# A change to a kernel

A Trainium2 kernel in raw Bass. Each change is traced through the code before it is run; then its result is given, and at the end why.

## The inputs

From the reference program:

~~~python
kernel_name = 'mk_flamingo_gated_d1_seqx_r2_88a314'
~~~

The reference program's inputs, by name, type and shape:

~~~text
x: float32 [4, 2048, 512]
ctx_1024: float32 [4, 128, 512]
g_xattn: float32 [1]
g_ffn: float32 [1]
L0_xattn_Wq: float32 [512, 512]
L0_xattn_bq: float32 [512]
L0_xattn_Wk: float32 [512, 512]
L0_xattn_bk: float32 [512]
L0_xattn_Wv: float32 [512, 512]
L0_xattn_bv: float32 [512]
L0_ffn_Wr: float32 [512, 8]
L0_ffn_br: float32 [8]
L0_ffn_W1: float32 [8, 512, 2048]
L0_ffn_b1: float32 [8, 2048]
L0_ffn_W2: float32 [8, 2048, 512]
L0_ffn_b2: float32 [8, 512]
~~~

## The kernel

This version passes the check below. Parts that the changes do not touch are left out, as marked.

~~~python
from contextlib import ExitStack
import concourse.bass as bass
from concourse import mybir
F32 = mybir.dt.float32
F32R = mybir.dt.float32r
U32 = mybir.dt.uint32
ALU = mybir.AluOpType
ACT = mybir.ActivationFunctionType
AX_X = mybir.AxisListType.X
P = 128
BATCH, SEQ, D = 4, 2048, 512
KEYS = 128
HIDDEN = 2048
EXPERTS = 8
KD = D // P
ROWS = 512
TPB = ROWS // P
BLOCKS = BATCH * SEQ // ROWS
BPS = SEQ // ROWS
TILES = BLOCKS * TPB
TPS = SEQ // P
FC = HIDDEN // P
LEAD = BPS + 1
RING = 4
AHEAD = 3
EPS = 1e-5
NORM = float(D) ** -0.5
BIG = 3.0e38
K_NEWTON = 0.5 ** (1.0 / 3.0)
S_NEWTON = 3.0 * K_NEWTON * K_NEWTON
def gated_block(nc, x, ctx_in, g_xattn, g_ffn, wq, bq, wk, bk, wv, bv, wr, br, w1, b1, w2, b2, ident_in, rank_in, out):
    ctx = ExitStack()
    with ctx:
        def sb(name, shape, dt=F32):
            return ctx.enter_context(nc.sbuf_tensor(name, shape, dt))
        def sem(name):
            return ctx.enter_context(nc.semaphore(name))
        x2_dram = nc.dram_tensor("x2_dram", (TILES, P, D), F32, kind="Internal").ap()
        xn2T_dram = nc.dram_tensor("xn2T_dram", (TILES, P, KD, P), F32, kind="Internal").ap()
# ... lines 40 to 50 left out
        h_lo = sb("h_lo", [P, 2, ROWS], F32R)
        m_all = sb("m_all", [P, KD, BATCH * KEYS])
        v_all = sb("v_all", [P, BATCH, D])
        cb_all = sb("cb_all", [P, BATCH * KEYS])
        ident = sb("ident", [P, P])
        wr_sb = sb("wr_sb", [P, KD, EXPERTS])
        br_sb = sb("br_sb", [1, EXPERTS])
# ... lines 58 to 65 left out
        xn = sb("xn", [P, D])
# ... lines 67 to 69 left out
        probs = sb("probs", [P, KEYS])
# ... lines 71 to 87 left out
        def in_w(at, n):
            per = (2 * D + 1) * FC
            flat = w_raw[:].rearrange("p f n -> p (f n)")
            assert (at + 1) * KD * D <= per
            return flat[:, at * KD * D:at * KD * D + KD * n].rearrange("p (k n) -> p k n", k=KD)
        wk_sb, wq_sb, wv_sb, wqT = (in_w(i, D) for i in range(4))
        bqb, ctxT, kT = in_w(4, P), in_w(5, P), in_w(6, P)
        ctx_seq = in_w(7, P).rearrange("p k n -> p (k n)")
        bv_sb = x2_blk[:, 0, :]
        bank = [ctx.enter_context(nc.psum_tensor(f"bank{i}", [P, 512], F32)) for i in range(8)]
        out_bank = bank[0:4]
        h_bank = bank[4:6]
        BESIDE = dict(s=bank[6], pT=bank[6], o=bank[6], xnT=bank[7], xn2T=bank[7], router=bank[7])
        ALONE = dict(s=bank[6], pT=bank[5], o=bank[4], xnT=bank[7], xn2T=bank[3], router=bank[5])
        ident_in_sem, wk_in, wq_in, wv_in, small_in = (sem(n) for n in ("ident_in", "wk_in", "wq_in", "wv_in", "small_in"))
        wqT_mm, wqT_act, wqT_dve, consts_done = (sem(n) for n in ("wqT_mm", "wqT_act", "wqT_dve", "consts_done"))
        ctx_loaded, ctxT_mm, ctxT_done = sem("ctx_loaded"), sem("ctxT_mm"), sem("ctxT_done")
        k_mm, k_done, m_mm, m_done = (sem(n) for n in ("k_mm", "k_done", "m_mm", "m_done"))
        v_mm, v_done, cb_mm, cb_done = (sem(n) for n in ("v_mm", "v_done", "cb_mm", "cb_done"))
        gates_done = sem("gates_done")
        x_loaded = [sem(f"x_loaded{i}") for i in range(4)]
        x2_stored = [sem(f"x2_stored{i}") for i in range(4)]
        xn2T_stored = [sem(f"xn2T_stored{i}") for i in range(2)]
        st_done = [sem(f"st_done{n}") for n in (1, 2)]
        mv_done, lnv_done, yk_done, ysq_done, newton_done, rstd_done = (
            sem(n) for n in ("mv_done", "lnv_done", "yk_done", "ysq_done", "newton_done", "rstd_done"))
        xn_done, xnT_mm, xnT_done = sem("xn_done"), sem("xnT_mm"), sem("xnT_done")
        s_mm, negs_done, s_read, p_done = (sem(n) for n in ("s_mm", "negs_done", "s_read", "p_done"))
        pT_mm, pT_done = sem("pT_mm"), sem("pT_done")
        pinv_done, coef_done, o_mm, x2_done = (sem(n) for n in ("pinv_done", "coef_done", "o_mm", "x2_done"))
        xn2_done, xn2T_mm, xn2T_done, sum_done = (sem(n) for n in ("xn2_done", "xn2T_mm", "xn2T_done", "sum_done"))
        xsum_done, router_mm, logits_done, top_done, reach_done, rank_done, expert_done = (
            sem(n) for n in ("xsum_done", "router_mm", "logits_done", "top_done", "reach_done", "rank_done", "expert_done"))
        w_loaded = [sem(f"w_loaded{f}") for f in range(FC)]
        b2_loaded = sem("b2_loaded")
        w_hi_done, w_lo_done, w_slot_free = sem("w_hi_done"), sem("w_lo_done"), sem("w_slot_free")
        xn2T_loaded, x2_loaded, out_stored = sem("xn2T_loaded"), sem("x2_loaded"), sem("out_stored")
        xhi_done, xlo_done = sem("xhi_done"), sem("xlo_done")
        h_mm, h_bank_free, h_hi_done, h_lo_done = (sem(n) for n in ("h_mm", "h_bank_free", "h_hi_done", "h_lo_done"))
        b2_added, out_mm, out_bank_free = sem("b2_added"), sem("out_mm"), sem("out_bank_free")
        def rows_of(w):
            return w.rearrange("(k p) n -> p k n", p=P)
        def loop(eng, lo, hi):
            return nc.Fori(lo, hi, engines=[eng.engine], hint_back_edge=True)
        def held(eng, v):
            return v if type(v) is int else eng.snap(eng.to_reg(v) if eng.engine == mybir.EngineType.SP else v)
        def wait(eng, s, v):
            if type(v) is not int or v > 0:
                eng.wait_ge(s, v)
        def sequence_of(eng, blk):
            return blk // BPS if type(blk) is int else nc.s_assert_within(eng.snap(blk >> 2), 0, BATCH - 1, skip_runtime_bounds_check_because="the loop ends at a fixed block")
        def parity(eng, blk):
            return at(blk % 2 if type(blk) is int else nc.s_assert_within(eng.snap(blk & 1), 0, 1, skip_runtime_bounds_check_because="the loop ends at a fixed block"), 1)
        def at(start, size):
            return slice(start, start + size) if type(start) is int else bass.ds(start, size)
        block = ctx.enter_context(nc.Block())
        @block.sync
        def _(sp):
            x2_blocks = x2_dram.rearrange("(s t) p n -> s p t n", t=TPB)
            xn2T_blocks = xn2T_dram.rearrange("(s t) p k n -> s p t k n", t=TPB)
            def load_x(m, q):
                sp.dma_start(x_ring[:, q, :], x[m, q]).then_inc(x_loaded[q], 16)
            def store_x2(m, q):
                n = held(sp, 4 * m + q + 1)
                wait(sp, x2_done, n)
                sp.dma_start(x2_dram[n - 1], x_ring[:, q, :]).then_inc(x2_stored[q], 16)
            def store_xn2T(m, q):
                n = held(sp, 4 * m + q + 1)
                wait(sp, xn2T_done, n)
                sp.dma_start(xn2T_dram[n - 1], xn2T_st[:, q % 2]).then_inc(xn2T_stored[q % 2], 16)
            def stores(m, q):
                first = type(m) is int and m == 0
                if q > 0:
                    store_x2(m, q - 1)
                elif not first:
                    store_x2(m - 1, 3)
                if q > 1:
                    store_xn2T(m, q - 2)
                elif not first:
                    store_xn2T(m - 1, q + 2)
            def load_ahead(m, q, last=False):
                if type(m) is int and m == 0 and q == 0:
                    load_x(m, 3)
                elif q == 0 or not last:
                    stored, normed = held(sp, 16 * (m + 1) if q else 16 * m), held(sp, 4 * m + q)
                    wait(sp, x2_stored[(q + 3) % 4], stored)
                    wait(sp, xn2_done, normed)
                    if q == 0:
                        load_x(m, 3)
                    else:
                        load_x(m + 1, q - 1)
            def load_ctx(b):
                wait(sp, ctxT_mm, held(sp, b))
                sp.dma_start(ctx_seq, ctx_in[b]).then_inc(ctx_loaded, 16)
            def load_chunks(e, f0, f1, used):
                for f in range(f0, f1):
# ... lines 184 to 186 left out
                    sp.dma_start(w_raw[:, f, 0:D].rearrange("p (k n) -> p k n", k=KD),
                                 w1[bass.ds(e, 1), :, cols].rearrange("e (k p) n -> p (e k) n", p=P)).then_inc(w_loaded[f], 16)
                    sp.dma_start(w_raw[:, f, D:2 * D], w2[bass.ds(e, 1), cols, :].rearrange("e p n -> p (e n)")).then_inc(w_loaded[f], 16)
                    with nc.allow_non_contiguous_dma(reason="one bias per partition"):
                        sp.dma_start(w_raw[:, f, 2 * D:2 * D + 1],
                                     b1[bass.ds(e, 1), cols].rearrange("e p -> p e")).then_inc(w_loaded[f], 16)
            def load_b2(e, used):
                if used is not None:
                    wait(sp, b2_added, held(sp, used))
                sp.dma_start(b2_cur[:], b2[bass.ds(e, 1), :].rearrange("e n -> (e n)").partition_broadcast(P)).then_inc(b2_loaded, 16)
            def chosen(m):
                wait(sp, expert_done, held(sp, m))
                return sp.value_load(expert[0:1, m:m + 1], min_val=0, max_val=EXPERTS - 1)
# ... lines 200 to 206 left out
            def store_out(s):
                wait(sp, out_bank_free, held(sp, 4 * s + 8))
                sp.dma_start(out[s], x2_blk[:]).then_inc(out_stored, 16)
            def load_x2(s):
# ... lines 211 to 214 left out
                sp.dma_start(x2_blk[:], x2_blocks[s]).then_inc(x2_loaded, 16)
            def ffn_block(s, att=True, last_att=False, switch=False, closing=False):
                if att:
                    stores(s + LEAD, 0)
                if closing:
                    store_x2(BLOCKS - 1, 3)
                    store_xn2T(BLOCKS - 1, 2)
                if not (type(s) is int and s == 0):
                    store_out(s - 1)
                if type(s) is not int or s < BLOCKS - 1:
                    load_xn2T(s + 1)
                load_x2(s)
                if att:
                    load_ahead(s + LEAD, 0, last_att)
                    stores(s + LEAD, 1)
                if closing:
                    store_xn2T(BLOCKS - 1, 3)
                if switch:
                    e = chosen(s + LEAD)
                    load_chunks(e, 0, 4, FC * s)
                if att:
                    load_ahead(s + LEAD, 1, last_att)
                for q in range(2, TPB):
                    if att:
                        stores(s + LEAD, q)
                    if switch:
                        load_chunks(e, 4 * q - 4, 4 * q, FC * s)
                    if att:
                        load_ahead(s + LEAD, q, last_att)
                if switch:
                    load_chunks(e, 12, 16, FC * s)
                    load_b2(e, 4 * s + 4)
            sp.dma_start(ident[:], ident_in).then_inc(ident_in_sem, 16)
            load_ctx(0)
            sp.dma_start(wk_sb, rows_of(wk)).then_inc(wk_in, 16)
            load_x(0, 0)
            with nc.allow_non_contiguous_dma(reason="small vectors, one value per partition"):
                sp.dma_start(bk_sb[:], bk.rearrange("(k p) -> p k", p=P)).then_inc(small_in, 16)
                sp.dma_start(bq_sb[:], bq.rearrange("(k p) -> p k", p=P)).then_inc(small_in, 16)
            sp.dma_start(wq_sb, rows_of(wq)).then_inc(wq_in, 16)
            load_x(0, 1)
            sp.dma_start(bv_sb, bv.partition_broadcast(P)).then_inc(small_in, 16)
            sp.dma_start(gates[:, 0:1], g_xattn.partition_broadcast(P)).then_inc(small_in, 16)
            sp.dma_start(gates[:, 1:2], g_ffn.partition_broadcast(P)).then_inc(small_in, 16)
            sp.dma_start(wr_sb[:], rows_of(wr)).then_inc(small_in, 16)
            sp.dma_start(br_sb[:], br[None, :]).then_inc(small_in, 16)
            sp.dma_start(rank_down[:], rank_in).then_inc(small_in, 16)
            sp.dma_start(wv_sb, rows_of(wv)).then_inc(wv_in, 16)
            load_x(0, 2)
            for q in range(TPB):
                stores(0, q)
                load_ahead(0, q)
                if q == 1:
                    load_ctx(1)
            with loop(sp, 1, BATCH - 1) as m:
                for q in range(TPB):
                    stores(m, q)
                    load_ahead(m, q)
                    if q == 1:
                        load_ctx(m + 1)
            for q in range(TPB):
                stores(BATCH - 1, q)
                load_ahead(BATCH - 1, q)
            stores(LEAD - 1, 0)
            load_xn2T(0)
            load_ahead(LEAD - 1, 0)
            stores(LEAD - 1, 1)
            load_ahead(LEAD - 1, 1)
            e = chosen(LEAD - 1)
            load_chunks(e, 0, 3, None)
            stores(LEAD - 1, 2)
            load_ahead(LEAD - 1, 2)
            load_chunks(e, 3, 6, None)
            stores(LEAD - 1, 3)
            load_ahead(LEAD - 1, 3)
            load_chunks(e, 6, FC, None)
            load_b2(e, None)
            ffn_block(0)
            with loop(sp, 1, 3) as s:
                ffn_block(s)
            ffn_block(3, switch=True)
            with loop(sp, 4, 7) as s:
                ffn_block(s)
            ffn_block(7, switch=True)
            with loop(sp, 8, 10) as s:
                ffn_block(s)
            ffn_block(10, last_att=True)
            ffn_block(11, att=False, switch=True, closing=True)
            with loop(sp, 12, 15) as s:
                ffn_block(s, att=False)
# ... lines 305 to 312 left out
        def _(pe):
            def mm(dst, lhsT, rhs, start, stop):
                return pe.matmul(dst, lhsT, rhs, start=start, stop=stop)
            def transpose_xn(n, bk):
# ... lines 317 to 322 left out
            def scores(n, bk, b, q):
# ... lines 324 to 326 left out
                if q == 0:
                    wait(pe, m_done, held(pe, b + 1))
                for k in range(KD):
                    last = mm(bk["s"][:, 0:KEYS], xnT[:, k, :], m_all[:, k, at(b * KEYS, KEYS)], k == 0, k == KD - 1)
                last.then_inc(s_mm, 1)
            def transpose_p(n, bk, q, m):
                wait(pe, p_done, n)
                if bk is ALONE and q == 2:
                    wait(pe, logits_done, held(pe, m))
                pe.transpose(bk["pT"][:, 0:P], probs[:], ident[:]).then_inc(pT_mm, 1)
            def attend(n, bk, b, q):
                wait(pe, pT_done, n)
                if bk is ALONE:
                    wait(pe, x2_done, held(pe, n - 1))
                if q == 0:
                    wait(pe, v_done, held(pe, b + 1))
                mm(bk["o"][:], pT[:], v_all[:, at(b, 1), :].rearrange("p o n -> p (o n)"), True, True).then_inc(o_mm, 1)
            def transpose_xn2(n, bk, q=0, m=0):
                wait(pe, xn2_done, n)
                if bk is ALONE:
                    wait(pe, xn2T_done, held(pe, n - 1))
                elif q == 1:
                    wait(pe, logits_done, held(pe, m))
                for k in range(KD):
                    last = pe.transpose(bk["xn2T"][:, k * P:(k + 1) * P], xn2[:, k * P:(k + 1) * P], ident[:])
                last.then_inc(xn2T_mm, 1)
            def router(m, bk):
                wait(pe, xsum_done, held(pe, m))
                for k in range(KD):
                    last = mm(bk["router"][0:1, 0:EXPERTS], xsum[:, k:k + 1], wr_sb[:, k, :], k == 0, k == KD - 1)
                last.then_inc(router_mm, 1)
            def slot_parts(m, q, bk):
                o_bk = BESIDE if type(m) is int and m == LEAD - 1 and q == TPB - 1 else bk
                n = held(pe, 4 * m + q + 1)
                b = sequence_of(pe, m)
                def part0():
                    transpose_xn(n, bk)
                def part1():
                    scores(n, bk, b, q)
                def part2():
                    transpose_p(n, bk, q, m)
                    if bk is BESIDE and q == 1:
                        router(m, bk)
                def part3():
                    attend(n, o_bk, b, q)
                def part4():
                    if not (type(m) is int and m == 0 and q == 0):
                        transpose_xn2(held(pe, n - 1), bk, q, m)
                return part0, part1, part2, part3, part4
            def ctx_transpose(b):
                wait(pe, ctx_loaded, held(pe, 16 * b + 16))
                wait(pe, v_done, held(pe, b))
                for k in range(KD):
                    last = pe.transpose(bank[0][:, k * P:(k + 1) * P], ctx_seq[:, k * P:(k + 1) * P], ident[:])
                last.then_inc(ctxT_mm, 1)
            def keys_part(b, h0, h1):
                if h0 == 0:
                    wait(pe, ctxT_done, held(pe, b + 1))
                    wait(pe, cb_done, held(pe, b))
                for h in range(h0, h1):
                    for k in range(KD):
                        last = mm(bank[1][:, h * P:(h + 1) * P], wk_sb[:, k, h * P:(h + 1) * P], ctxT[:, k, :], k == 0, k == KD - 1)
                if h1 == KD:
                    last.then_inc(k_mm, 1)
            def values_part(b, k0, k1):
                for k in range(k0, k1):
                    last = mm(bank[0][:], ctxT[:, k, :], wv_sb[:, k, :], k == 0, k == KD - 1)
                if k1 == KD:
                    last.then_inc(v_mm, 1)
            def folded_part(b, d0, d1):
                if d0 == 0:
                    wait(pe, k_done, held(pe, b + 1))
                    wait(pe, m_done, held(pe, b))
                for d in range(d0, d1):
                    for h in range(KD):
                        last = mm(bank[2][:, d * P:(d + 1) * P], wqT[:, h, d * P:(d + 1) * P], kT[:, h, :], h == 0, h == KD - 1)
                if d1 == KD:
                    last.then_inc(m_mm, 1)
            def bias_scores(b):
                for h in range(KD):
                    last = mm(bank[1][:, 0:KEYS], bqb[:, h, :], kT[:, h, :], h == 0, h == KD - 1)
                last.then_inc(cb_mm, 1)
            def attention_block(m, with_keys):
                units = [lambda: ctx_transpose(m)]
                units += [lambda h=h: keys_part(m, h, h + 1) for h in range(KD)]
                units += [lambda k=k: values_part(m, k, k + 1) for k in range(KD)]
                units += [lambda d=d: folded_part(m, d, d + 1) for d in range(KD)]
                units += [lambda: bias_scores(m)]
                def gap(n):
                    for unit in units[:n] if with_keys else []:
                        unit()
                    del units[:n]
                for q in range(TPB):
                    part0, part1, part2, part3, _ = slot_parts(m, q, ALONE)
                    part0()
                    if not (type(m) is int and m == 0 and q < 2):
                        transpose_xn2(held(pe, 4 * m + q - 1), ALONE)
                    gap(1)
                    part1()
                    gap(2)
                    part2()
                    part3()
                    if q == 1 and not (type(m) is int and m == 0):
                        router(m, ALONE)
                    if q > 1:
                        gap(1)
            def ffn_up(c, f, xs):
                wait(pe, w_lo_done, held(pe, c + 1))
                wait(pe, h_bank_free, held(pe, c + 1))
                dst, slot = h_bank[f % 2][:], f % RING
                for k in range(KD):
                    hi = w_hi[:, slot, k * P:(k + 1) * P]
                    lo = w_lo[:, slot, k * P:(k + 1) * P]
                    mm(dst, hi, xn2T_hi[:, xs, k, :].rearrange("p o n -> p (o n)"), k == 0, False)
                    mm(dst, hi, xn2T_lo[:, xs, k, :].rearrange("p o n -> p (o n)"), False, False)
                    last = mm(dst, lo, xn2T_hi[:, xs, k, :].rearrange("p o n -> p (o n)"), False, k == KD - 1)
                last.then_inc(h_mm, 1)
            def ffn_down(c, f):
                slot = f % RING
                whi, wlo = w_hi[:, slot, D:2 * D], w_lo[:, slot, D:2 * D]
                n = held(pe, c + 1)
                wait(pe, h_hi_done, n)
                for t in range(TPB):
                    if f == 0:
                        wait(pe, out_bank_free, held(pe, 4 * (c // FC) + t + 1 if type(c) is int else (c >> 2) + t + 1))
                    cols = slice(t * P, (t + 1) * P)
                    mm(out_bank[t][:], h_hi[:, f % 2, cols], whi, f == 0, False)
                    mm(out_bank[t][:], h_hi[:, f % 2, cols], wlo, False, False)
                wait(pe, h_lo_done, n)
                for t in range(TPB):
                    last = mm(out_bank[t][:], h_lo[:, f % 2, t * P:(t + 1) * P], whi, False, f == FC - 1)
                    if f == FC - 1 and t < TPB - 1:
                        last.then_inc(out_mm, 1)
                last.then_inc(w_slot_free, 1)
            def ffn_block(s, att=True, closing=False):
                xs = parity(pe, s)
                wait(pe, xlo_done, held(pe, KD * s + KD))
                for f in range(FC):
                    c = FC * s + f
                    if att and f % 4 == 0:
                        parts = slot_parts(s + LEAD, f // 4, BESIDE)
                    ffn_up(c, f, xs)
                    if f > 0:
                        ffn_down(c - 1, f - 1)
                    if att:
                        parts[f % 4]()
                        if f % 4 == 3:
                            parts[4]()
                    if closing and f == 3:
                        transpose_xn2(TILES, BESIDE)
                    if closing and f == 6:
                        wait(pe, xn2T_done, TILES)
                        router(BLOCKS, BESIDE)
                ffn_down(FC * s + FC - 1, FC - 1)
            pe.wait_ge(ident_in_sem, 16)
            ctx_transpose(0)
            pe.wait_ge(wk_in, 16)
            keys_part(0, 0, KD)
            pe.wait_ge(wq_in, 16)
            for h in range(KD):
                for k in range(KD):
                    last = pe.transpose(bank[3 + h][:, k * P:(k + 1) * P], wq_sb[:, k, h * P:(h + 1) * P], ident[:])
                last.then_inc(wqT_mm, 1)
            pe.sem_inc(w_slot_free, RING)
            pe.wait_ge(wqT_act, 2)
            pe.wait_ge(wqT_dve, 2)
            folded_part(0, 0, KD)
            pe.wait_ge(consts_done, 4)
            bias_scores(0)
            pe.wait_ge(wv_in, 16)
            values_part(0, 0, KD)
            attention_block(0, False)
            with loop(pe, 1, BATCH) as m:
                attention_block(m, True)
            attention_block(LEAD - 1, False)
            transpose_xn2(LEAD * TPB - 1, ALONE)
            lead_tiles = LEAD * TPB
            pe.wait_ge(cb_done, BATCH)
            pe.wait_ge(m_done, BATCH)
            pe.wait_ge(v_done, BATCH)
            pe.wait_ge(xn2T_done, lead_tiles - 1)
            pe.wait_ge(pT_done, lead_tiles)
            pe.wait_ge(x2_done, lead_tiles - 1)
            pe.sem_inc(h_bank_free, 2)
            pe.sem_inc(out_bank_free, TPB)
            with loop(pe, 0, BLOCKS - LEAD) as s:
                ffn_block(s)
            ffn_block(BLOCKS - LEAD, att=False, closing=True)
            with loop(pe, BLOCKS - LEAD + 1, BLOCKS) as s:
                ffn_block(s, att=False)
        @block.scalar
        def _(act):
            A = nc.scalar.activation
            def ln_v_of(r):
                wait(act, mv_done, r)
                A(ln_v[:], mean_var[:, :, 1], ACT.Ln, bias=eps_c[:]).then_inc(lnv_done, 1)
            def inverse_roots(r):
                wait(act, lnv_done, r)
                A(y_k[:], ln_v[:], ACT.Exp, bias=lnk_c[:], scale=-0.5).then_inc(yk_done, 1)
                wait(act, yk_done, r)
                A(y_sq[:], y_k[:], ACT.Square).then_inc(ysq_done, 1)
            def exp_scores(n):
                wait(act, s_read, n)
                A(probs[:], neg_s[:], ACT.Exp, bias=neg_max[:], scale=-1.0, accum_out=p_sum[:]).then_inc(p_done, 1)
            def copy_pT(n, bk):
                wait(act, pT_mm, n)
                wait(act, o_mm, held(act, n - 1))
                A(pT[:], bk["pT"][:, 0:P], ACT.Copy).then_inc(pT_done, 1)
# ... lines 535 to 538 left out
            def copy_xn2T(n, q, m, bk):
                wait(act, xn2T_mm, n)
                wait(act, xn2T_stored[q % 2], held(act, 32 * m + 16 * (q // 2)))
                wait(act, sum_done, held(act, n - 2))
                A(xn2T_st[:, q % 2].rearrange("p k n -> p (k n)"), bk["xn2T"][:], ACT.Copy, scale=-1.0).then_inc(xn2T_done, 1)
            def slot_parts(m, q, bk):
                first = type(m) is int and m == 0 and q == 0
                n = held(act, 4 * m + q + 1)
                def part0():
                    copy_xnT(n, bk)
                def part1():
                    r = held(act, n + 1)
                    ln_v_of(r)
                    if bk is BESIDE:
                        exp_scores(n)
                    inverse_roots(r)
                    if bk is ALONE:
                        exp_scores(n)
                def part2():
                    copy_pT(n, bk)
                def part3():
                    if not first:
                        if q > 0:
                            copy_xn2T(held(act, n - 1), q - 1, m, bk)
                        else:
                            copy_xn2T(held(act, n - 1), 3, m - 1, bk)
                return part0, part1, part2, part3
            def copy_ctxT(b):
                wait(act, ctxT_mm, held(act, b + 1))
                A(ctxT.rearrange("p k n -> p (k n)"), bank[0][:], ACT.Copy).then_inc(ctxT_done, 1)
            def copy_folded(b):
                wait(act, m_mm, held(act, b + 1))
                A(m_all[:, :, at(b * KEYS, KEYS)], bank[2][:].rearrange("p (k n) -> p k n", k=KD), ACT.Copy).then_inc(m_done, 1)
            def copy_bias(b):
                wait(act, cb_mm, held(act, b + 1))
                A(cb_all[:, at(b * KEYS, KEYS)], bank[1][:, 0:KEYS], ACT.Copy).then_inc(cb_done, 1)
            def split_hi(c, f, b):
                wait(act, w_loaded[f], held(act, 48 * b + 48))
                wait(act, w_slot_free, held(act, c + 1))
                A(w_hi[:, f % RING, :], w_raw[:, f, 0:2 * D], ACT.Copy).then_inc(w_hi_done, 1)
            def split_xn2T(s, k):
                if k == 0:
                    wait(act, xn2T_loaded, held(act, 16 * s + 16))
                par = parity(act, s)
                A(xn2T_hi[:, par, k, :].rearrange("p o (t n) -> p (o t) n", n=P), xn2T_raw[:, :, k, :], ACT.Copy).then_inc(xhi_done, 1)
            def hidden(c, f):
# ... lines 585 to 587 left out
                A(h_full[:, f % 2, :], h_bank[f % 2][:], ACT.Relu, bias=b1_cur[:, f:f + 1]).then_inc(h_bank_free, 1)
            def ffn_block(s, att=True, last=False, closing=False):
                b = sequence_of(act, s)
                b_next = None if last else sequence_of(act, s + 1)
                for f in range(FC):
                    c = FC * s + f
                    if att and f % 4 == 0:
                        parts = slot_parts(s + LEAD, f // 4, BESIDE)
                    hidden(c, f)
                    if att:
                        parts[f % 4]()
                    if closing and f == 1:
                        ln_v_of(TILES + 2)
                        inverse_roots(TILES + 2)
                    if closing and f == 3:
                        copy_xn2T(TILES, 3, BLOCKS - 1, BESIDE)
                    if f + AHEAD < FC:
                        split_hi(c + AHEAD, f + AHEAD, b)
                    elif not last:
                        split_hi(c + AHEAD, f + AHEAD - FC, b_next)
                    if not last and f >= 8 and f % 2 == 0:
                        split_xn2T(s + 1, (f - 8) // 2)
            copy_ctxT(0)
            act.wait_ge(small_in, 16 * 8)
            A(gates[:], gates[:], ACT.Tanh).then_inc(gates_done, 1)
            for h in (0, 2):
                act.wait_ge(wqT_mm, h + 1)
                A(wqT[:, h, :], bank[3 + h][:], ACT.Copy).then_inc(wqT_act, 1)
            nc.scalar.preload_act_table_set("natural_log_exp_and_others")
            act.wait_ge(consts_done, 3)
            ln_v_of(1)
            inverse_roots(1)
            copy_folded(0)
            copy_bias(0)
            def attention_block(m, with_keys=False, last=False):
                for q in range(TPB):
                    part0, part1, part2, _ = slot_parts(m, q, ALONE)
                    part0()
                    if q > 1:
                        copy_xn2T(held(act, 4 * m + q - 1), q - 2, m, ALONE)
                    elif not (type(m) is int and m == 0):
                        copy_xn2T(held(act, 4 * m + q - 1), q + 2, m - 1, ALONE)
                    if with_keys and q == 0:
                        copy_ctxT(m)
                    part1()
                    part2()
                    if with_keys and q == 3:
                        copy_folded(m)
                        copy_bias(m)
                    if last and q in (1, 2):
                        split_xn2T(0, 2 * q - 2)
                        split_xn2T(0, 2 * q - 1)
            attention_block(0)
            with loop(act, 1, BATCH) as m:
                attention_block(m, with_keys=True)
            attention_block(LEAD - 1, last=True)
            split_hi(0, 0, 0)
            copy_xn2T(LEAD * TPB - 1, 2, LEAD - 1, ALONE)
            for f in range(1, AHEAD):
                split_hi(f, f, 0)
            with loop(act, 0, BLOCKS - LEAD) as s:
                ffn_block(s)
            ffn_block(BLOCKS - LEAD, att=False, closing=True)
            with loop(act, BLOCKS - LEAD + 1, BLOCKS - 1) as s:
                ffn_block(s, att=False)
            ffn_block(BLOCKS - 1, att=False, last=True)
        @block.vector
        def _(dve):
            V = nc.vector
            def ln_stats(n, w, src):
                V.bn_stats(stats[w][:], src).then_inc(st_done[w], 1)
            def ln_aggregate(w, last):
                agg = V.bn_aggr(mean_var[:, w, :], stats[w][:])
                if last:
                    agg.then_inc(mv_done, 1)
# ... lines 663 to 670 left out
            def ln_apply(w, src, dst, done):
                V.tensor_scalar(dst, src, mean_var[:, w, 0:1], neg_rstd[:, w:w + 1], ALU.subtract, ALU.mult).then_inc(done, 1)
            def output(n, q, bk):
# ... lines 674 to 678 left out
                ln_stats(n, 1, x_ring[:, q, :])
            def slot_parts(m, q, bk, last_tile=False):
                first = type(m) is int and m == 0 and q == 0
                n = held(dve, 4 * m + q + 1)
# ... lines 683 to 692 left out
                def part0():
                    if not last_tile:
                        wait(dve, x_loaded[next_q], held(dve, 16 * (m + 1) if q < 3 else 16 * (m + 2)))
                        ln_stats(held(dve, n + 1), 0, x_ring[:, next_q, :])
                    if bk is BESIDE:
                        sums()
                    if not first:
                        output(held(dve, n - 1), prev_q, bk)
                    if bk is ALONE and q == 2 and not (type(m) is int and m == 0):
                        choose_expert(m, bk)
                def part1():
                    if not first:
                        wait(dve, st_done[1], held(dve, n - 1))
                    if not last_tile:
                        wait(dve, st_done[0], held(dve, n + 1))
                    if q == 0:
                        wait(dve, cb_done, held(dve, b + 1))
                    wait(dve, p_done, held(dve, n - 1))
                    wait(dve, s_mm, n)
                    V.scalar_tensor_tensor(out=neg_s[:], in0=bk["s"][:, 0:KEYS], scalar=-1.0, in1=cb_all[:, keys],
                                           op0=ALU.mult, op1=ALU.subtract).then_inc(negs_done, 1)
                    if not first:
                        ln_aggregate(1, last_tile)
                    if not last_tile:
                        ln_aggregate(0, True)
                    wait(dve, negs_done, n)
                    V.tensor_reduce(neg_max[:], neg_s[:], AX_X, ALU.min).then_inc(s_read, 1)
                    if bk is ALONE:
                        sums()
# ... lines 722 to 725 left out
                def part2():
                    ln_rstd(held(dve, n + 1))
                    if bk is BESIDE:
                        normed_x2()
                    if not last_tile:
                        wait(dve, xnT_mm, n)
                        ln_apply(0, x_ring[:, next_q, :], xn[:], xn_done)
                    if bk is ALONE:
                        normed_x2()
                    wait(dve, p_done, n)
                    V.reciprocal(p_inv[:], p_sum[:]).then_inc(pinv_done, 1)
                    wait(dve, pinv_done, n)
                    V.tensor_scalar(coef[:], p_inv[:], gate_x[:], NORM, ALU.mult, ALU.mult).then_inc(coef_done, 1)
                    if bk is BESIDE and q == 1:
                        choose_expert(m, bk)
                return part0, part1, part2
            def add_bk(b):
                wait(dve, k_mm, held(dve, b + 1))
                V.tensor_tensor(kT, bank[1][:].rearrange("p (k n) -> p k n", k=KD),
                                bk_sb[:].rearrange("p (k o) -> p k o", o=1).to_broadcast([P, KD, P]), ALU.add).then_inc(k_done, 1)
            def add_bv(b):
                wait(dve, v_mm, held(dve, b + 1))
                V.tensor_tensor(v_all[:, at(b, 1), :].rearrange("p o n -> p (o n)"), bank[0][:], bv_sb, ALU.add).then_inc(v_done, 1)
            def token_sums(n, q, m):
                wait(dve, xn2T_done, n)
                in_seq = m % BPS if type(m) is int else nc.s_assert_within(dve.snap(m & (BPS - 1)), 0, BPS - 1, skip_runtime_bounds_check_because="the loop ends at a fixed block")
                col = at(in_seq * TPB + q, 1)
                V.reduce_sum(tok_sums[:, :, col], xn2T_st[:, q % 2], AX_X).then_inc(sum_done, 1)
            def sum_sequence(m):
                wait(dve, sum_done, held(dve, 4 * m))
                V.reduce_sum(xsum[:], tok_sums[:], AX_X).then_inc(xsum_done, 1)
            def choose_expert(m, bk):
                mv = held(dve, m)
                wait(dve, router_mm, mv)
                V.scalar_tensor_tensor(out=logits[:], in0=bk["router"][0:1, 0:EXPERTS], scalar=1.0 / SEQ, in1=br_sb[:],
                                       op0=ALU.mult, op1=ALU.add).then_inc(logits_done, 1)
# ... lines 762 to 774 left out
            def split_xn2T(s, k):
                wait(dve, xhi_done, held(dve, KD * s + k + 1))
                par = parity(dve, s)
                V.tensor_tensor(xn2T_lo[:, par, k, :].rearrange("p o (t n) -> p (o t) n", n=P), xn2T_raw[:, :, k, :],
                                xn2T_hi[:, par, k, :].rearrange("p o (t n) -> p (o t) n", n=P).bitcast(F32),
                                ALU.subtract).then_inc(xlo_done, 1)
            def add_b2(s, t):
                if t == 0:
                    wait(dve, x2_loaded, held(dve, 16 * s + 16))
                    wait(dve, b2_loaded, held(dve, 16 * (s // BPS + 1) if type(s) is int else 16 * ((s >> 2) + 1)))
                V.scalar_tensor_tensor(out=x2_blk[:, t, :], in0=b2_cur[:], scalar=gate_f[:], in1=x2_blk[:, t, :],
                                       op0=ALU.mult, op1=ALU.add).then_inc(b2_added, 1)
            def finish(s, t):
                if t < TPB - 1:
                    wait(dve, out_mm, held(dve, (TPB - 1) * s + t + 1))
                else:
                    wait(dve, w_slot_free, held(dve, RING + FC * s + FC))
                V.scalar_tensor_tensor(out=x2_blk[:, t, :], in0=out_bank[t][:], scalar=gate_f[:], in1=x2_blk[:, t, :],
                                       op0=ALU.mult, op1=ALU.add).then_inc(out_bank_free, 1)
            def ffn_block(s, att=True, last_att=False, last=False, closing=False):
                for f in range(FC):
                    c = FC * s + f
                    if att and f % 4 == 0:
                        parts = slot_parts(s + LEAD, f // 4, BESIDE, last_att and f == 12)
                    hidden_lo(c, f)
                    if att and f % 4 < 3:
                        parts[f % 4]()
                    if closing and f == 0:
                        output(TILES, 3, BESIDE)
                    if closing and f == 1:
                        wait(dve, st_done[1], TILES)
                        token_sums(TILES - 1, 2, BLOCKS - 1)
                        ln_aggregate(1, True)
                    if closing and f == 3:
                        wait(dve, xn2T_mm, TILES - 1)
                        ln_rstd(TILES + 2)
                        ln_apply(1, x_ring[:, 3, :], xn2[:], xn2_done)
                    if closing and f == 5:
                        token_sums(TILES, 3, BLOCKS - 1)
                        sum_sequence(BLOCKS)
                    if closing and f == 6:
                        choose_expert(BLOCKS, BESIDE)
                    if not last and f >= 8 and f % 2 == 0:
                        split_xn2T(s + 1, (f - 8) // 2)
                    if f >= 8 and f % 2 == 1:
                        add_b2(s, (f - 9) // 2)
                wait(dve, b2_added, held(dve, TPB * s + TPB))
                for t in range(TPB):
                    finish(s, t)
            V.memset(eps_c[:], EPS).then_inc(consts_done, 1)
            V.memset(lnk_c[:], LN_K).then_inc(consts_done, 1)
            V.memset(tok_sums[:], 0.0)
            V.memset(mean_var[:], 1.0).then_inc(consts_done, 1)
            dve.wait_ge(consts_done, 3)
            dve.wait_ge(x_loaded[0], 16)
            ln_stats(1, 0, x_ring[:, 0, :])
            dve.wait_ge(st_done[0], 1)
            ln_aggregate(0, True)
            dve.wait_ge(small_in, 16 * 8)
            add_bk(0)
            V.tensor_copy(bqb, bq_sb[:].rearrange("p (k o) -> p k o", o=1).to_broadcast([P, KD, P])).then_inc(consts_done, 1)
            for h in (1, 3):
                dve.wait_ge(wqT_mm, h + 1)
                V.tensor_copy(wqT[:, h, :], bank[3 + h][:]).then_inc(wqT_dve, 1)
            dve.wait_ge(gates_done, 1)
            V.tensor_copy(gate_x[:], gates[:, 0:1])
            V.tensor_copy(gate_f[:], gates[:, 1:2]).then_inc(consts_done, 1)
            ln_rstd(1)
            ln_apply(0, x_ring[:, 0, :], xn[:], xn_done)
            add_bv(0)
            dve.wait_ge(consts_done, 5)
            for q in range(TPB):
                for part in slot_parts(0, q, ALONE):
                    part()
            with loop(dve, 1, BATCH) as m:
                for q in range(TPB):
                    if q == 2:
                        add_bk(m)
                    if q == 3:
                        add_bv(m)
                    for part in slot_parts(m, q, ALONE):
                        part()
            for q in range(TPB):
                for part in slot_parts(LEAD - 1, q, ALONE):
                    part()
            with loop(dve, 0, BLOCKS - LEAD - 1) as s:
                ffn_block(s)
            ffn_block(BLOCKS - LEAD - 1, last_att=True)
            ffn_block(BLOCKS - LEAD, att=False, closing=True)
            with loop(dve, BLOCKS - LEAD + 1, BLOCKS - 1) as s:
                ffn_block(s, att=False)
            ffn_block(BLOCKS - 1, att=False, last=True)
        @block.gpsimd
        def _(pool):
            for k in range(KD):
                pool.wait_ge(xhi_done, k + 1)
                nc.gpsimd.tensor_tensor(xn2T_lo[:, 0, k, :].rearrange("p (t n) -> p t n", n=P), xn2T_raw[:, :, k, :],
                                        xn2T_hi[:, 0, k, :].rearrange("p (t n) -> p t n", n=P).bitcast(F32),
                                        ALU.subtract).then_inc(xlo_done, 1)
            with loop(pool, 0, BLOCKS) as s:
                for f in range(FC):
                    wait(pool, w_hi_done, held(pool, FC * s + f + 1))
# ... lines 877 to 879 left out
LN_K = -0.23104906018664842
_INS = ["x", "ctx_1024", "g_xattn", "g_ffn", "L0_xattn_Wq", "L0_xattn_bq", "L0_xattn_Wk", "L0_xattn_bk",
        "L0_xattn_Wv", "L0_xattn_bv", "L0_ffn_Wr", "L0_ffn_br", "L0_ffn_W1", "L0_ffn_b1", "L0_ffn_W2", "L0_ffn_b2"]
def kernel(**inputs):
    import numpy as np
    import concourse.bacc as bacc
    from concourse.bass_utils import run_bass_kernel_spmd
    nc = bacc.Bacc("TRN2", target_bir_lowering=False, num_devices=1)
    arrays, args = {}, []
    for name in _INS:
# ... lines 890 to 893 left out
        args.append(nc.dram_tensor(f"in_{name}", a.shape, mybir.dt.from_np(a.dtype), kind="ExternalInput").ap())
    arrays["identity"] = np.eye(P, dtype=np.float32)
    args.append(nc.dram_tensor("identity", (P, P), F32, kind="ExternalInput").ap())
    arrays["rank_down"] = np.arange(EXPERTS, 0, -1, dtype=np.float32)[None, :]
    args.append(nc.dram_tensor("rank_down", (1, EXPERTS), F32, kind="ExternalInput").ap())
    out = nc.dram_tensor("out", (BLOCKS, TPB, P, D), F32, kind="ExternalOutput").ap()
# ... lines 900 to 903 left out
~~~

## The check

Each version is built for the chip and then run in the instruction-level simulator with its race detector on. The run must end, and the outputs must be finite and agree with the reference within bounds. A version can fail by a data race, a semaphore race, a deadlock, NaN or inf, wrong values, a read of memory that it has not written, or a refusal by the build. The simulator fills memory that was never written with NaN and refuses most reads of bytes that still belong to an earlier tile.

## Change 1, to the kernel above

~~~diff
--- before.py
+++ after.py
@@ -23,6 +23,7 @@
 LEAD = BPS + 1
 RING = 4
 AHEAD = 3
+WARM_UP = 14
 EPS = 1e-5
 NORM = float(D) ** -0.5
 BIG = 3.0e38
@@ -104,7 +105,7 @@
         ctx_loaded, ctxT_mm, ctxT_done = sem("ctx_loaded"), sem("ctxT_mm"), sem("ctxT_done")
         k_mm, k_done, m_mm, m_done = (sem(n) for n in ("k_mm", "k_done", "m_mm", "m_done"))
         v_mm, v_done, cb_mm, cb_done = (sem(n) for n in ("v_mm", "v_done", "cb_mm", "cb_done"))
-        gates_done = sem("gates_done")
+        gates_done, warm_done = sem("gates_done"), sem("warm_done")
         x_loaded = [sem(f"x_loaded{i}") for i in range(4)]
         x2_stored = [sem(f"x2_stored{i}") for i in range(4)]
         xn2T_stored = [sem(f"xn2T_stored{i}") for i in range(2)]
@@ -246,7 +247,8 @@
                     load_b2(e, 4 * s + 4)
             sp.dma_start(ident[:], ident_in).then_inc(ident_in_sem, 16)
             load_ctx(0)
-            sp.dma_start(wk_sb, rows_of(wk)).then_inc(wk_in, 16)
+            for half in (slice(0, D // 2), slice(D // 2, D)):
+                sp.dma_start(wk_sb[:, :, half], rows_of(wk)[:, :, half]).then_inc(wk_in, 16)
             load_x(0, 0)
             with nc.allow_non_contiguous_dma(reason="small vectors, one value per partition"):
                 sp.dma_start(bk_sb[:], bk.rearrange("(k p) -> p k", p=P)).then_inc(small_in, 16)
@@ -261,17 +263,15 @@
             sp.dma_start(rank_down[:], rank_in).then_inc(small_in, 16)
             sp.dma_start(wv_sb, rows_of(wv)).then_inc(wv_in, 16)
             load_x(0, 2)
+            load_ctx(1)
             for q in range(TPB):
                 stores(0, q)
                 load_ahead(0, q)
-                if q == 1:
-                    load_ctx(1)
             with loop(sp, 1, BATCH - 1) as m:
+                load_ctx(m + 1)
                 for q in range(TPB):
                     stores(m, q)
                     load_ahead(m, q)
-                    if q == 1:
-                        load_ctx(m + 1)
             for q in range(TPB):
                 stores(BATCH - 1, q)
                 load_ahead(BATCH - 1, q)
@@ -406,30 +406,33 @@
                 for h in range(KD):
                     last = mm(bank[1][:, 0:KEYS], bqb[:, h, :], kT[:, h, :], h == 0, h == KD - 1)
                 last.then_inc(cb_mm, 1)
-            def attention_block(m, with_keys):
-                units = [lambda: ctx_transpose(m)]
-                units += [lambda h=h: keys_part(m, h, h + 1) for h in range(KD)]
-                units += [lambda k=k: values_part(m, k, k + 1) for k in range(KD)]
-                units += [lambda d=d: folded_part(m, d, d + 1) for d in range(KD)]
-                units += [lambda: bias_scores(m)]
-                def gap(n):
-                    for unit in units[:n] if with_keys else []:
-                        unit()
-                    del units[:n]
+            def first_half(b):
+                return ([lambda: ctx_transpose(b)] + [lambda h=h: keys_part(b, h, h + 1) for h in range(KD)]
+                        + [lambda k=k: values_part(b, k, k + 1) for k in (0, 1)])
+            def second_half(b):
+                return ([lambda k=k: values_part(b, k, k + 1) for k in (2, 3)]
+                        + [lambda d=d: folded_part(b, d, d + 1) for d in range(KD)] + [lambda: bias_scores(b)])
+            def keep_clock():
+                for _ in range(KD):
+                    mm(bank[2][:, 0:P], ident[:], ident[:], True, True)
+            def attention_block(m, fill):
                 for q in range(TPB):
                     part0, part1, part2, part3, _ = slot_parts(m, q, ALONE)
+                    before_scores, after_scores, after_output = fill[q]
                     part0()
                     if not (type(m) is int and m == 0 and q < 2):
                         transpose_xn2(held(pe, 4 * m + q - 1), ALONE)
-                    gap(1)
+                    for piece in before_scores:
+                        piece()
                     part1()
-                    gap(2)
+                    for piece in after_scores:
+                        piece()
                     part2()
                     part3()
                     if q == 1 and not (type(m) is int and m == 0):
                         router(m, ALONE)
-                    if q > 1:
-                        gap(1)
+                    for piece in after_output:
+                        piece()
             def ffn_up(c, f, xs):
                 wait(pe, w_lo_done, held(pe, c + 1))
                 wait(pe, h_bank_free, held(pe, c + 1))
@@ -478,27 +481,38 @@
                         wait(pe, xn2T_done, TILES)
                         router(BLOCKS, BESIDE)
                 ffn_down(FC * s + FC - 1, FC - 1)
+            pe.wait_ge(warm_done, 1)
+            for _ in range(WARM_UP):
+                mm(bank[7][:, 0:P], xn[:, 0:P], xn[:, P:2 * P], True, True)
             pe.wait_ge(ident_in_sem, 16)
             ctx_transpose(0)
             pe.wait_ge(wk_in, 16)
-            keys_part(0, 0, KD)
+            keys_part(0, 0, KD // 2)
+            pe.wait_ge(wk_in, 32)
+            keys_part(0, KD // 2, KD)
             pe.wait_ge(wq_in, 16)
             for h in range(KD):
                 for k in range(KD):
                     last = pe.transpose(bank[3 + h][:, k * P:(k + 1) * P], wq_sb[:, k, h * P:(h + 1) * P], ident[:])
                 last.then_inc(wqT_mm, 1)
             pe.sem_inc(w_slot_free, RING)
+            pe.wait_ge(wv_in, 16)
+            values_part(0, 0, 2)
             pe.wait_ge(wqT_act, 2)
             pe.wait_ge(wqT_dve, 2)
             folded_part(0, 0, KD)
             pe.wait_ge(consts_done, 4)
             bias_scores(0)
-            pe.wait_ge(wv_in, 16)
-            values_part(0, 0, KD)
-            attention_block(0, False)
-            with loop(pe, 1, BATCH) as m:
-                attention_block(m, True)
-            attention_block(LEAD - 1, False)
+            values_part(0, 2, KD)
+            u = first_half(1)
+            attention_block(0, [([u[0]], [u[1]], []), ([], u[2:4], []), ([], u[4:6], []), ([], [u[6]], [])])
+            with loop(pe, 1, BATCH - 1) as m:
+                u = second_half(m) + first_half(m + 1)
+                attention_block(m, [([u[0]], u[1:3], []), ([], u[3:6], [u[6]]), ([u[7]], u[8:10], [u[10]]), ([u[11]], u[12:14], [])])
+            u = second_half(BATCH - 1)
+            attention_block(BATCH - 1, [([], u[0:2], []), ([], u[2:4], []), ([], u[4:6], []), ([], [u[6]], [])])
+            pe.wait_ge(m_done, BATCH)
+            attention_block(LEAD - 1, [([], [keep_clock], [])] * TPB)
             transpose_xn2(LEAD * TPB - 1, ALONE)
             lead_tiles = LEAD * TPB
             pe.wait_ge(cb_done, BATCH)
@@ -619,7 +633,7 @@
             inverse_roots(1)
             copy_folded(0)
             copy_bias(0)
-            def attention_block(m, with_keys=False, last=False):
+            def attention_block(m, ctxT_at=None, folded_at=None, last=False):
                 for q in range(TPB):
                     part0, part1, part2, _ = slot_parts(m, q, ALONE)
                     part0()
@@ -627,19 +641,20 @@
                         copy_xn2T(held(act, 4 * m + q - 1), q - 2, m, ALONE)
                     elif not (type(m) is int and m == 0):
                         copy_xn2T(held(act, 4 * m + q - 1), q + 2, m - 1, ALONE)
-                    if with_keys and q == 0:
-                        copy_ctxT(m)
+                    if q == ctxT_at:
+                        copy_ctxT(m + 1)
                     part1()
                     part2()
-                    if with_keys and q == 3:
+                    if q == folded_at:
                         copy_folded(m)
                         copy_bias(m)
                     if last and q in (1, 2):
                         split_xn2T(0, 2 * q - 2)
                         split_xn2T(0, 2 * q - 1)
-            attention_block(0)
-            with loop(act, 1, BATCH) as m:
-                attention_block(m, with_keys=True)
+            attention_block(0, ctxT_at=0)
+            with loop(act, 1, BATCH - 1) as m:
+                attention_block(m, ctxT_at=2, folded_at=1)
+            attention_block(BATCH - 1, folded_at=3)
             attention_block(LEAD - 1, last=True)
             split_hi(0, 0, 0)
             copy_xn2T(LEAD * TPB - 1, 2, LEAD - 1, ALONE)
@@ -746,6 +761,14 @@
             def add_bv(b):
                 wait(dve, v_mm, held(dve, b + 1))
                 V.tensor_tensor(v_all[:, at(b, 1), :].rearrange("p o n -> p (o n)"), bank[0][:], bv_sb, ALU.add).then_inc(v_done, 1)
+            def attention_block(m, bk_after=None, bv_after=None):
+                for q in range(TPB):
+                    for part in slot_parts(m, q, ALONE):
+                        part()
+                    if q == bv_after:
+                        add_bv(m)
+                    if q == bk_after:
+                        add_bk(m + 1)
             def token_sums(n, q, m):
                 wait(dve, xn2T_done, n)
                 in_seq = m % BPS if type(m) is int else nc.s_assert_within(dve.snap(m & (BPS - 1)), 0, BPS - 1, skip_runtime_bounds_check_because="the loop ends at a fixed block")
@@ -821,6 +844,7 @@
                 wait(dve, b2_added, held(dve, TPB * s + TPB))
                 for t in range(TPB):
                     finish(s, t)
+            V.memset(xn[:, 0:2 * P], 0.0).then_inc(warm_done, 1)
             V.memset(eps_c[:], EPS).then_inc(consts_done, 1)
             V.memset(lnk_c[:], LN_K).then_inc(consts_done, 1)
             V.memset(tok_sums[:], 0.0)
@@ -843,20 +867,11 @@
             ln_apply(0, x_ring[:, 0, :], xn[:], xn_done)
             add_bv(0)
             dve.wait_ge(consts_done, 5)
-            for q in range(TPB):
-                for part in slot_parts(0, q, ALONE):
-                    part()
-            with loop(dve, 1, BATCH) as m:
-                for q in range(TPB):
-                    if q == 2:
-                        add_bk(m)
-                    if q == 3:
-                        add_bv(m)
-                    for part in slot_parts(m, q, ALONE):
-                        part()
-            for q in range(TPB):
-                for part in slot_parts(LEAD - 1, q, ALONE):
-                    part()
+            attention_block(0, bk_after=3)
+            with loop(dve, 1, BATCH - 1) as m:
+                attention_block(m, bk_after=3, bv_after=0)
+            attention_block(BATCH - 1, bv_after=0)
+            attention_block(LEAD - 1)
             with loop(dve, 0, BLOCKS - LEAD - 1) as s:
                 ffn_block(s)
             ffn_block(BLOCKS - LEAD - 1, last_att=True)
~~~

### Trace

1. The hunks, in order.
- Constant `WARM_UP = 14`, and a new semaphore `warm_done`.
- SP: the `wk_sb` load becomes two column-half DMAs, both incrementing `wk_in` by 16.
- SP: `load_ctx(1)` moves ahead of block 0's stores, and `load_ctx(m + 1)` moves to the head of each loop trip (m = 1, 2).
- PE: `units`/`gap` become `first_half`, `second_half`, `keep_clock` (bank 2, `ident`) and a `fill` list.
- PE start: 14 matmuls from `xn` into bank 7; waits `wk_in` 16, then 32; `values_part(0)` is split in two around `folded_part(0)` and `bias_scores(0)`.
- PE blocks: 0 peeled, loop 1..2, 3 peeled, then block 4 with `keep_clock`.
- ACT: `copy_ctxT` and `copy_folded`/`copy_bias` move. DVE: `add_bk`/`add_bv` move, and there is a memset of `xn[:, 0:256]`.

2. Warm-up. Who writes `xn[:, 0:2 * P]` first? `V.memset(xn[:, 0:2 * P], 0.0).then_inc(warm_done, 1)` is DVE's first instruction, and PE waits `warm_done` 1. The matmul operands are fp32 [128,128] in SBUF, with the output in 512 bytes of bank 7. DVE next writes `xn` in `ln_apply(0, ...)`, and before that it passes `dve.wait_ge(wqT_mm, h + 1)` with h = 3. That increment sits on a transpose issued after the 14 matmuls, and the Trainium skill's TensorE page says MATMULs complete in program order, so the overwrite is ordered. Nothing else touches bank 7 until `transpose_xn`, on PE itself.

3. The `wk` split: bytes. `wk_sb[:, :, half]` is [128, 4, 256] on both sides. `keys_part(0, 0, KD // 2)` reads columns 0..255, which is exactly the first half. The second call has h0 = 2 and skips the `ctxT_done` wait, which the first call already made. The shapes are consistent.

4. The `wk` split: semaphore. Does `pe.wait_ge(wk_in, 16)` prove that the first half has landed? SP issues both halves back to back:
`for half in (slice(0, D // 2), slice(D // 2, D)):` / `sp.dma_start(...).then_inc(wk_in, 16)`
No wait stands between them. Both span 128 partitions, so each runs on 16 DMA engines, each posting +1 when its own share lands. The Trainium skill's DMA page says these engines finish independently and that, with two DMAs in flight on one semaphore, the later one's early completions can fill the count before the earlier has fully landed. For example, with eight engines finished with both halves and eight with neither, `wk_in` is 16 while half the first load is missing. Being on one queue does not help, because completion is not FIFO per issuing engine. The wait at 16 can therefore be met by a mix of the two DMAs' increments. `pe.wait_ge(wk_in, 32)` is sound, but it comes after `keys_part(0, 0, 2)` has read `wk_sb`. `ctxT_done` is no substitute, since it concerns `ctxT`.

5. Does another printed wait accept a partial count of concurrent DMAs? `small_in` is only awaited at 16 * 8, its total. `w_loaded[f]` is awaited at 48 per expert, all three loads. `ctx_loaded` has a single load in flight, since `load_ctx` waits `ctxT_mm`. `x_loaded` has one semaphore per slot. The `wk_in` wait at 16 is the only one of its kind printed.

6. Prologue order. `values_part(0, 0, 2)` starts bank 0 after `copy_ctxT(0)` has read it (`ctxT_done` 1 in `keys_part`). `folded_part` uses bank 2 and `bias_scores` bank 1, so the open accumulation in bank 0 keeps its bits until `values_part(0, 2, KD)`. `bias_scores(0)` overwrites bank 1 after `k_done` 1. These orders hold.

7. Fill lists. `first_half` has 1 + 4 + 2 = 7 units and `second_half` 2 + 4 + 1 = 7. Block 0 uses u[0], u[1], u[2:4], u[4:6], u[6]: all seven. A loop trip uses 0, 1:3, 3:6, 6, 7, 8:10, 10, 11, 12:14: all fourteen. Block 3 uses 0:2, 2:4, 4:6, 6. No unit is lost.

8. Could `scores` deadlock on `m_done`, with folding of m inside block m? Its b is `sequence_of(pe, m)` = m // 4, so blocks 0..3 need only `m_done` 1, and block 4 needs 2. Both are available in time.

9. Block 0: `ctx_transpose(1)` needs `ctx_loaded` 32 (SP `load_ctx(1)` after `ctxT_mm` 1) and `v_done` 1 (`add_bv(0)`, before DVE's block 0). ACT's `copy_ctxT(1)` at q = 0 comes after PE's transpose, and `keys_part(1, 0, 1)` waits `ctxT_done` 2 and `cb_done` 1. `k_mm` reaches 2 at q = 2; DVE's `add_bk(1)` follows q = 3.

10. Middle trip, m = 1: values k = 2, 3 finish at q0, so `v_mm` = 2. `folded_part(1)` waits `k_done` 2 and `m_done` 1. `add_bv(1)` after q0 gives `v_done` 2, which u[7], `ctx_transpose(2)`, waits for before overwriting bank 0. ACT's `copy_folded(1)`/`copy_bias(1)` at the end of q1 wait for u[5] and u[6]; the `copy_pT` those depend on precedes them. u[8] waits `ctxT_done` 3 and `cb_done` 2. SP's `load_ctx(2)` waits `ctxT_mm` 2, reached in block 0. `kT` is rewritten only after `k_mm` 3, later on PE than `bias_scores(1)`. No cycle appears. Parts of `sums` and `slot_parts` are left out and are not guessed at.

11. Last trips: block 3 folds across q1..q2, bias is at q3, and ACT copies at `folded_at=3`. `pe.wait_ge(m_done, BATCH)` precedes `keep_clock`, so bank 2 has been read by `copy_folded(3)`. No other engine reads bank 2 until the FFN's `f == 0` start overwrites it on the same engine.

12. Weighing. The rearranged pipeline holds. The fault is in the prologue: the `wk_in` wait at 16, which increments from either half-load can satisfy. It is an ambiguous semaphore wait, with a possible early read of `wk_sb` behind it. A detector that checks which increments can meet a wait should stop there first. The remaining doubt is whether it treats same-queue loads as ordered. The forecast is a semaphore race.

Verdict before the run: it fails with a semaphore race (chance of passing: 23 in 100).

### Result

The version failed with a semaphore race.

~~~text
SemaphoreRace: PE (I-2275) waits for semaphore $101 wk_in >= 16, which can be met by SP (I-54) (incremented it to 16) and also by SP (I-55) (incremented it to 32): on hardware the wait may pass after either.
~~~

## Trying a fix

Step 4 of the trace already found this fault. The two half loads are I-54 and I-55 on SP, both increments of semaphore $101 `wk_in`, and I-2275 is the PE wait for 16. Each half needs a semaphore of its own.

~~~diff
--- before.py
+++ after.py
@@ -106,5 +106,5 @@
         k_mm, k_done, m_mm, m_done = (sem(n) for n in ("k_mm", "k_done", "m_mm", "m_done"))
         v_mm, v_done, cb_mm, cb_done = (sem(n) for n in ("v_mm", "v_done", "cb_mm", "cb_done"))
-        gates_done, warm_done = sem("gates_done"), sem("warm_done")
+        gates_done, warm_done, wk_in2 = sem("gates_done"), sem("warm_done"), sem("wk_in2")
         x_loaded = [sem(f"x_loaded{i}") for i in range(4)]
         x2_stored = [sem(f"x2_stored{i}") for i in range(4)]
@@ -248,6 +248,6 @@
             sp.dma_start(ident[:], ident_in).then_inc(ident_in_sem, 16)
             load_ctx(0)
-            for half in (slice(0, D // 2), slice(D // 2, D)):
-                sp.dma_start(wk_sb[:, :, half], rows_of(wk)[:, :, half]).then_inc(wk_in, 16)
+            for half, half_in in ((slice(0, D // 2), wk_in), (slice(D // 2, D), wk_in2)):
+                sp.dma_start(wk_sb[:, :, half], rows_of(wk)[:, :, half]).then_inc(half_in, 16)
             load_x(0, 0)
             with nc.allow_non_contiguous_dma(reason="small vectors, one value per partition"):
@@ -489,5 +489,5 @@
             pe.wait_ge(wk_in, 16)
             keys_part(0, 0, KD // 2)
-            pe.wait_ge(wk_in, 32)
+            pe.wait_ge(wk_in2, 16)
             keys_part(0, KD // 2, KD)
             pe.wait_ge(wq_in, 16)
~~~

With one load per semaphore, a count of 16 on `wk_in` can only mean that the first half has landed, and 16 on `wk_in2` the second. Both waits stand before the `keys_part` calls that read those columns, and the split load is kept. The patch takes one more semaphore, which should fit. The larger doubt is a fault in the moved pipeline work that the first message hid; the orders of banks 0 to 2, `ctxT` and `kT` recount cleanly. Chance of passing: 80 in 100.

The patched version passed the check.

The pass confirms that a semaphore for each half removes the race, and no later fault showed in the moved pipeline work; the patched version was not run on a chip. It cures the fault: 16 on `wk_in` or on `wk_in2` now has one source, and each wait precedes the call that reads its half. It gives up nothing of the change but one more semaphore, and no other printed wait needs the same mending.

## Why change 1 failed

A wait for less than the total of the increments in flight proves that one load has landed only if no other load in flight can supply part of that count. The Trainium skill's DMA page gives the ground: the engines of a DMA finish independently, and a semaphore is wanted for each transfer in flight. A chip could multiply stale `wk_sb` columns. Before the change one DMA incremented `wk_in`, so 16 was its whole count.

The trace in hindsight. Step 4 decided it, and its remark that the wait for 32 comes after the first read holds.

Step 11 holds as well: bank 2 is `out_bank[2]`, `pe.wait_ge(m_done, BATCH)` puts the read by `copy_folded(3)` before `keep_clock`, and DVE's `finish` reads the bank only after the FFN's `f == 0` start.

The first result settles step 12's doubt: the increments of these two loads, issued back to back on one queue, are not treated as ordered at the wait for 16. The pass of the patched version agrees with steps 6 to 11, which found the moved pipeline sound, though step 10 set aside parts of `sums` and `slot_parts` as left out. The fill lists recount to 7 and 14.

To carry over. When one load is split into several DMAs on one semaphore, check every wait for less than the total of the increments in flight; a part waited for separately while others may be in flight needs its own semaphore, or the later parts must be issued only after it has landed.
